# A change to a kernel

A Trainium2 kernel in raw Bass. Each change is traced through the code before it is run; then its result is given, and at the end why.

## The inputs

From the reference program:

~~~python
kernel_name = 'mk_perceiver_d2_seqx_r8_e2c65c'
~~~

The reference program's inputs, by name, type and shape:

~~~text
x: float32 [4, 128, 128]
ctx_1024: float32 [4, 2048, 128]
L0_xattn_Wq: float32 [128, 128]
L0_xattn_bq: float32 [128]
L0_xattn_Wk: float32 [128, 128]
L0_xattn_bk: float32 [128]
L0_xattn_Wv: float32 [128, 128]
L0_xattn_bv: float32 [128]
L0_xattn_Wo: float32 [128, 128]
L0_xattn_bo: float32 [128]
L0_attn_W_in: float32 [128, 512]
L0_attn_conv_w: float32 [256, 1, 4]
L0_attn_conv_b: float32 [256]
L0_attn_W_x: float32 [256, 40]
L0_attn_W_dt: float32 [8, 256]
L0_attn_b_dt: float32 [256]
L0_attn_A_log: float32 [256, 16]
L0_attn_D: float32 [256]
L0_attn_W_out: float32 [256, 128]
L0_ffn_w_gate: float32 [512, 128]
L0_ffn_w_up: float32 [512, 128]
L0_ffn_w_down: float32 [128, 512]
L1_xattn_Wg: float32 [128, 128]
L1_xattn_bg: float32 [128]
L1_xattn_Wo: float32 [128, 128]
L1_xattn_bo: float32 [128]
L1_attn_w_qkv: float32 [384, 128]
L1_attn_w_proj: float32 [128, 128]
L1_attn_b_proj: float32 [128]
L1_attn_rel_bias_table: float32 [32, 16]
L1_ffn_W1: float32 [512, 128]
L1_ffn_b1: float32 [512]
L1_ffn_W2: float32 [128, 512]
L1_ffn_b2: float32 [128]
~~~

## The kernel

This version passes the check below. Parts that the changes do not touch are left out, as marked.

~~~python
from contextlib import ExitStack
import concourse.bass as bass
from concourse import mybir
ALU = mybir.AluOpType
ACT = mybir.ActivationFunctionType
F32 = mybir.dt.float32
BF16 = mybir.dt.bfloat16
AX = mybir.AxisListType.X
P = 128
NB = 4
D = 128
T = NB * P
NH, HD = 16, 8
HG = 4
NG = NH // HG
KEYS = 2048
NC = KEYS // P
DH = 2
NS = 16
DTR = 8
CONV = 4
INNER = 512
IC = INNER // P
NDA = 4
# ... lines 25 to 42 stand in the diff
        out[name] = (at, at + width)
        at += width
    return out, at
def two_layers(nc, early, cols, late, rows, ctx_T, ctx, out):
    st = ExitStack()
    with st:
        def sb(name, shape, dt=F32):
            return st.enter_context(nc.sbuf_tensor(name, shape, dt))
        def sem(name):
            return st.enter_context(nc.semaphore(name))
        ea, n_early = places(EARLY)
        co, n_cols = places(COLS)
# ... lines 55 to 58 left out
        rows_sb = sb("rows_sb", [P, len(ROWS), D])
        def E(name):
            return early_sb[:, ea[name][0]:ea[name][1]]
        def C(name, i=0, n=1):
            return cols_sb[:, co[name][0] + i:co[name][0] + i + n]
        def L(name):
            return late_sb[:, la[name][0]:la[name][1]]
        def row(name):
            return rows_sb[:, ROWS.index(name), :]
# ... lines 68 to 74 stand in the diff
        X = [E("x").rearrange("p (b d) -> p b d", b=NB)]
        X += [sb(f"x{i}", [P, NB, D])[:, :, :] for i in range(1, 7)]
        xb = sb("xb", [P, NB, D])
# ... lines 78 to 81 left out
        xn = sb("xn", [P, NB, D])
        xn_T = sb("xn_T", [P, T])
        ones = sb("ones", [P, P])
        eps_col = sb("eps_col", [P, 1])
# ... lines 86 to 99 stand in the diff
        def turn(branch, shape, dt=F32, at=None):
            size = 1
            for n in shape:
                size *= n
            words = size if dt == F32 else size // 2
            at = used.get(branch, 0) if at is None else at
            used[branch] = at + words
            assert used[branch] <= REGION, (branch, used[branch])
            flat = region[:, at:at + words]
            if dt != F32:
# ... lines 110 to 119 stand in the diff
        delta = turn("ssm", [DH, T])
        du = turn("ssm", [DH, T])
        a_neg = sb("a_neg", [P, DH, NS])
        loop_at = used["ssm"]
        conv = turn("ssm", [DH, 2, T])
        sp = turn("ssm", [DH, 3, T])
        bc_rest = turn("ssm", [T])
        dt_low = turn("ssm", [T])
        state = turn("ssm", [3, T], at=loop_at)
        c_sb = turn("ssm", [2, T])
        read = turn("ssm", [3, T])
        y1 = turn("ssm", [DH, T])
        y2 = turn("ssm", [DH, T])
# ... lines 133 to 140 stand in the diff
        w_diag = sb("w_diag", [2, 2])
        q_abs = sb("q_abs", [P, NB])
        q_step = sb("q_step", [P, NB])
# ... lines 144 to 147 left out
        q_rnd = turn("swiglu", [NB, D])
        xq = sb("xq", [P, NB, D], BF16)
        xq_T = sb("xq_T", [P, T], BF16)
        sw = turn("swiglu", [2, INNER])
        hid = turn("swiglu", [2, INNER])
# ... lines 153 to 155 left out
        h_mul = sb("h_mul", [P, NB])
        h_out = sb("h_out", [P, NB])
        h_rnd = turn("swiglu", [2, INNER])
# ... lines 159 to 165 stand in the diff
        top_c = sb("top_c", [P, NB])
        shift = sb("shift", [P, NB])
        part_sum = sb("part_sum", [P, NB, 4])
        sums = sb("sums", [P, NB])
        inv = sb("inv", [P, NB])
# ... lines 171 to 176 stand in the diff
        rng = sb("rng", [P, 2, 2])
        zs = sb("zs", [P, 2, 8])
        t1 = turn("mlp", [NB, D])
        t2 = turn("mlp", [NB, D])
        h_T = turn("mlp", [IC, T])
        h_ext = sb("h_ext", [P, 2, IC])
        h_r1 = turn("mlp", [IC, T])
        h_r2 = turn("mlp", [2, T])
        h_q = turn("mlp", [IC, T], BF16)
# ... lines 186 to 196 stand in the diff
            g_ps g_sb g_scores c_gate_ps c_gate row_max shift p2 p2T p2T_sb mix mix_sb fin
            ext ext_ps ext_diag rng zs xq8 xq8T xq8T_sb hid_ps hid_sb h_round h_q down8""".split()
        S = {n: sem("s_" + n) for n in names}
        ctx_T_in = [sem(f"s_ctx_T_in{b}") for b in range(NB)]
        ctx_in = [sem(f"s_ctx_in{b}") for b in range(NB)]
        def done(ins, name):
            return ins.then_inc(S[name], 1)
        block = st.enter_context(nc.Block())
        @block.sync
        def _(sp_):
            sp_.dma_start(early_sb[:, :], early).then_inc(S["early_in"], 16)
# ... lines 208 to 216 stand in the diff
            sp_.wait_ge(S["bias_sb"], 1)
# ... lines 218 to 223 stand in the diff
                sp_.wait_ge(S["x_ready"], 5 * NB + b + 1)
                sp_.dma_start(out[b], X[6][:, b, :]).then_inc(S["stored"], 16)
            sp_.wait_ge(S["stored"], 16 * NB)
        @block.gpsimd
        def _(pool):
            steps = [0]
            def link(ins):
                done(ins, "pool_step")
# ... lines 232 to 239 stand in the diff
                pool.wait_ge(S["rows_in"], 16)
                if i:
                    pool.wait_ge(S["x_ready"], NB * i)
                else:
# ... lines 244 to 249 stand in the diff
            for i, name in enumerate(w_names):
                top_q = 1.0 if i < 3 else 127.0
                link(pool.tensor_scalar(w_tmp[:, 0, :], L(name), w_inv[:, i:i + 1], ROUND, ALU.mult, ALU.add))
                link(pool.tensor_scalar(w_tmp[:, 1, :], w_tmp[:, 0, :], -ROUND, top_q, ALU.add, ALU.min))
                done(pool.tensor_scalar(wq[i][:, :], w_tmp[:, 1, :], -top_q, None, ALU.max), "w_quant")
            for k in range(NS * DH):
# ... lines 256 to 260 left out
                done(pool.tensor_tensor(read[:, k % 3, :], state[:, k % 3, :], c_sb[:, n % 2, :], ALU.mult), "read")
            add_bias(3, "bo1", 1)
            add_bias(4, "b_proj", 2)
            add_bias(5, "b2", 3)
        @block.scalar
        def _(act):
            steps = [0]
            def link(ins):
                done(ins, "act_step")
                steps[0] += 1
                act.wait_ge(S["act_step"], steps[0])
            def rsqrt_var(i):
                act.wait_ge(S["ln_mv"], NB * (i + 1))
                link(act.activation(lnv[:, :], mv[:, :, 1], ACT.Ln, bias=eps_col[:, :]))
                done(act.activation(rstd[:, :], lnv[:, :], ACT.Exp, scale=-0.5), "ln_rstd")
# ... lines 276 to 305 stand in the diff
            act.wait_ge(S["early_in"], 16)
            done(act.activation(ident_b[:, :], ident, ACT.Copy), "consts")
# ... lines 308 to 320 stand in the diff
                                    ACT.Copy), "xi_sb")
            act.wait_ge(S["res_ps"], DH)
            for hf in range(DH):
                done(act.activation(gate[:, hf, :], bank[2 + hf][:, :], ACT.Silu), "gate_sb")
            for hf in range(DH):
                act.wait_ge(S["conv"], hf + 1)
                done(act.activation(u[:, hf, :], conv[:, hf, 1, :], ACT.Silu, bias=C("conv_b", hf)), "u")
            act.preload_act_table_set("natural_log_exp_and_others")
            act.wait_ge(S["dbc_ps"], 1)
            done(act.activation(dt_low[96:96 + DTR, :], bank[6][96:96 + DTR, :], ACT.Copy), "dt_sb")
            done(act.activation(bc_parts[:, :], bank[6][0:3 * BC, :], ACT.Copy), "bc_hi")
            for hf in range(DH):
                act.wait_ge(S["dt_ps"], hf + 1)
                done(act.activation(sp[:, hf, 0, :], bank[4 + hf][:, :], ACT.Identity, bias=C("b_dt", hf)), "sp_z")
                act.wait_ge(S["sp_z"], hf + 1)
                link(act.activation(sp[:, hf, 1, :], sp[:, hf, 0, :], ACT.Abs))
                link(act.activation(sp[:, hf, 2, :], sp[:, hf, 1, :], ACT.Exp, scale=-1.0))
# ... lines 338 to 340 left out
            for k in range(NS * DH):
# ... lines 342 to 350 left out
                src = delta[:, hf, :].rearrange("p (b t) -> p b t", b=NB)[:, :, 1:]
# ... lines 352 to 357 left out
            for b in range(NB + 1):
# ... lines 359 to 364 left out
                if b >= 1:
# ... lines 366 to 369 left out
                    done(act.activation(hq_T[:, c % 2].rearrange("p c t -> p (c t)"),
                                        bank[5 + c % 2][:, 0:256].bitcast(BF16), ACT.Copy), "hqT_sb")
# ... lines 372 to 375 left out
            done(act.activation(g_T[:, :], bank[6][:, :], ACT.Copy), "g_sb")
            for b in range(NB):
                act.wait_ge(S["shift"], b + 1)
                for g in range(4):
                    if b >= 2:
                        act.wait_ge(S["p2T"], 4 * (b - 2) + g + 1)
                    done(act.activation(p2[:, b % 2, g, :], bank[g][:, :], ACT.Exp, bias=shift[:, b:b + 1],
                                        accum_out=part_sum[:, b, g:g + 1]), "p2")
                act.wait_ge(S["mix"], 4 * (b + 1))
                if b >= 2:
                    act.wait_ge(S["fin"], b - 1)
                done(act.activation(mix_T[:, b % 2, :], bank[6][:, (b % 2) * P:(b % 2) * P + P], ACT.Copy), "mix_sb")
# ... lines 388 to 394 stand in the diff
            act.wait_ge(S["xq8T"], 1)
            done(act.activation(xq_T[:, :], bank[7][:, 0:256].bitcast(BF16), ACT.Copy), "xq8T_sb")
            act.wait_ge(S["zs"], 1)
            for c in range(IC):
                act.wait_ge(S["hid_ps"], c + 1)
                done(act.activation(h_T[:, c, :], bank[c][:, :], ACT.Gelu, scale=zs[:, 0, 5:6],
                                    bias=C("b1", c)), "hid_sb")
            act.wait_ge(S["zs"], 2)
            for c in range(IC):
                done(act.activation(h_r1[:, c, :], h_T[:, c, :], ACT.Identity, scale=zs[:, 1, 1:2], bias=round_col[:, :]),
                     "h_round")
        @block.vector
        def _(dve):
            steps = [0]
            def link(ins):
                done(ins, "dve_step")
                steps[0] += 1
                dve.wait_ge(S["dve_step"], steps[0])
            def layer_norm(i):
                if i:
                    dve.wait_ge(S["x_ready"], NB * i)
                else:
                    dve.wait_ge(S["early_in"], 16)
                for b in range(NB):
                    link(dve.bn_stats(stats[:, b, :], X[i][:, b, :]))
                for b in range(NB):
                    done(dve.bn_aggr(mv[:, b, :], stats[:, b, :]), "ln_mv")
                dve.wait_ge(S["ln_mv"], NB * (i + 1))
                dve.wait_ge(S["ln_rstd"], i + 1)
# ... lines 424 to 483 stand in the diff
                for j in range(HG):
                    if ph == 0:
                        ins = dve.tensor_scalar(q_heads[:, j, :], bank[6][:, :], C("bq"), C("head_mask", j),
                                                ALU.add, ALU.mult)
                    else:
                        ins = dve.tensor_scalar(q_heads[:, j, :], bank[6][:, :], C("head_mask", j), None, ALU.mult)
                done(ins, "q_heads")
            def range_of_all(i, pair):
                dve.wait_ge(S["ext_ps"], 2 * i + 1)
                link(dve.tensor_reduce(ext_row[:, i:i + 1], bank[7][0:2, 384:512], AX, ALU.max))
                done(dve.tensor_scalar(ext_diag[:, i, :], ident[0:2, 0:2], ext_row[:, i:i + 1], None, ALU.mult), "ext_diag")
                dve.wait_ge(S["ext_ps"], 2 * i + 2)
                link(dve.tensor_copy(rng[:, i, :], bank[7][:, 256:258]))
            def affine_scale(i, w):
                z = zs[:, i, :]
                link(dve.tensor_tensor(z[:, 6:7], rng[:, i, 0:1], rng[:, i, 1:2], ALU.add))
                link(dve.tensor_scalar(z[:, 0:1], z[:, 6:7], INV255, 1e-8, ALU.mult, ALU.max))
                link(dve.reciprocal(z[:, 1:2], z[:, 0:1]))
                link(dve.tensor_tensor(z[:, 5:6], z[:, 0:1], w_scale[:, w:w + 1], ALU.mult))
                link(dve.tensor_scalar(z[:, 7:8], rng[:, i, 1:2], z[:, 1:2], ROUND, ALU.mult, ALU.add))
                link(dve.tensor_scalar(z[:, 6:7], z[:, 7:8], -ROUND, -128.0, ALU.add, ALU.add))
                link(dve.tensor_scalar(z[:, 2:3], z[:, 6:7], -128.0, 127.0, ALU.max, ALU.min))
                link(dve.tensor_scalar(z[:, 3:4], z[:, 2:3], -1.0, ROUND - 128.0, ALU.mult, ALU.add))
                done(dve.tensor_scalar(z[:, 4:5], z[:, 2:3], -1.0, ROUND + 127.0, ALU.mult, ALU.add), "zs")
                dve.wait_ge(S["zs"], i + 1)
            done(dve.memset(eps_col[:, :], EPS), "ones_set")
            dve.wait_ge(S["ones_set"], 2)
# ... lines 511 to 532 stand in the diff
                acc = [conv[:, hf, j, :].rearrange("p (b t) -> p b t", b=NB) for j in range(2)]
                link(dve.tensor_scalar(acc[0], taps[0], C("conv_w", hf * CONV), None, ALU.mult))
                link(dve.scalar_tensor_tensor(acc[1], taps[1], C("conv_w", hf * CONV + 1), acc[0], ALU.mult, ALU.add))
                link(dve.scalar_tensor_tensor(acc[0], taps[2], C("conv_w", hf * CONV + 2), acc[1], ALU.mult, ALU.add))
                done(dve.scalar_tensor_tensor(acc[1], taps[3], C("conv_w", hf * CONV + 3), acc[0], ALU.mult, ALU.add),
# ... lines 538 to 571 left out
                link(dve.scalar_tensor_tensor(y1[:, hf, :], u[:, hf, :], C("d_skip", hf), bank[6 + hf][:, :],
                                              ALU.mult, ALU.add))
# ... lines 574 to 576 left out
                done(dve.tensor_tensor(X[2][:, b, :], bank[b][:, 0:P], X[1][:, b, :], ALU.add), "x_ready")
# ... lines 578 to 586 left out
            dve.wait_ge(S["w_scaled"], 1)
# ... lines 588 to 625 left out
            def finish_gated(b):
                dve.wait_ge(S["p2"], 4 * b + 4)
                link(dve.tensor_reduce(sums[:, b:b + 1], part_sum[:, b, :], AX, ALU.add))
                link(dve.reciprocal(inv[:, b:b + 1], sums[:, b:b + 1]))
                dve.wait_ge(S["fin"], b + 1)
                dve.wait_ge(S["xb_ready"], 2)
                done(dve.scalar_tensor_tensor(X[4][:, b, :], bank[7][:, 128 + (b % 2) * P:256 + (b % 2) * P],
                                              inv[:, b:b + 1], xb[:, b, :], ALU.mult, ALU.add), "x_ready")
# ... lines 634 to 642 left out
                    maxima(b + 1)
                finish_gated(b)
# ... lines 645 to 652 stand in the diff
            flat = xn[:, :, :].rearrange("p b d -> p (b d)")
            link(dve.tensor_reduce(ext[:, 0, 0:1], flat, AX, ALU.max))
            done(dve.tensor_reduce(ext[:, 0, 1:2], flat, AX, ALU.min, negate=True), "ext")
            range_of_all(0, ext)
            affine_scale(0, 3)
            link(dve.tensor_scalar(t1[:, :, :], xn[:, :, :], zs[:, 0, 1:2], ROUND, ALU.mult, ALU.add))
            link(dve.tensor_scalar(t2[:, :, :], t1[:, :, :], zs[:, 0, 3:4], zs[:, 0, 4:5], ALU.max, ALU.min))
            done(dve.tensor_scalar(xq[:, :, :], t2[:, :, :], -ROUND, None, ALU.add), "xq8")
            for c in range(IC):
                dve.wait_ge(S["hid_sb"], c + 1)
                link(dve.tensor_reduce(h_ext[:, 0, c:c + 1], h_T[:, c, :], AX, ALU.max))
                link(dve.tensor_reduce(h_ext[:, 1, c:c + 1], h_T[:, c, :], AX, ALU.min, negate=True))
            done(dve.tensor_reduce(ext[:, 1, :], h_ext[:, :, :], AX, ALU.max), "ext")
            range_of_all(1, ext)
            affine_scale(1, 4)
            for c in range(IC):
                dve.wait_ge(S["h_round"], c + 1)
                link(dve.tensor_scalar(h_r2[:, c % 2, :], h_r1[:, c, :], zs[:, 1, 3:4], zs[:, 1, 4:5], ALU.max, ALU.min))
                done(dve.tensor_scalar(h_q[:, c, :], h_r2[:, c % 2, :], -ROUND, None, ALU.add), "h_q")
            dve.wait_ge(S["xb_ready"], 4)
            for b in range(NB):
                dve.wait_ge(S["down8"], b + 1)
                done(dve.scalar_tensor_tensor(X[6][:, b, :], bank[4 + b][:, 0:D], zs[:, 1, 5:6], xb[:, b, :],
                                              ALU.mult, ALU.add), "x_ready")
        @block.tensor
        def _(pe):
            def mm(dst, lhsT, rhs, start=True, stop=True):
                return pe.matmul(dst, lhsT, rhs, start=start, stop=stop)
            def turn_xn(i, n):
                for b in range(NB):
                    pe.wait_ge(S["xn"], NB * i + b + 1)
                    ins = pe.transpose(bank[7][:, b * P:b * P + P], xn[:, b, :], ident)
                done(ins, "xnT")
                pe.wait_ge(S["xnT_sb"], n + 1)
# ... lines 687 to 771 stand in the diff
                done(mm(bank[hf][:, :], L("w_in")[:, hf * P:hf * P + P], xn_T[:, :]), "xi_ps")
            for hf in range(DH):
                done(mm(bank[2 + hf][:, :], L("w_in")[:, (2 + hf) * P:(3 + hf) * P], xn_T[:, :]), "res_ps")
            for hf in range(DH):
                pe.wait_ge(S["u"], hf + 1)
                ins = mm(bank[6][0:DBC, :], L("w_x")[:, hf * DBC:(hf + 1) * DBC], u[:, hf, :], hf == 0, hf == DH - 1)
            done(ins, "dbc_ps")
            pe.wait_ge(S["dt_sb"], 1)
            for hf in range(DH):
                done(mm(bank[4 + hf][:, :], L("w_dt")[96:96 + DTR, hf * P:hf * P + P], dt_low[96:96 + DTR, :]), "dt_ps")
# ... lines 782 to 814 left out
            pe.wait_ge(S["w_quant"], 5)
            def down(b):
                pe.wait_ge(S["hqT_sb"], b + 1)
                if b >= 2:
                    pe.wait_ge(S["x_ready"], 2 * NB + b - 1)
# ... lines 820 to 866 left out
            for b in range(NB):
# ... lines 868 to 881 left out
                if b >= 1:
                    pe.wait_ge(S["x_ready"], 3 * NB + b)
# ... lines 884 to 892 left out
            pe.wait_ge(S["q_heads"], 2)
            pe.wait_ge(S["v_sb"], NB + 1)
# ... lines 895 to 915 left out
def buckets():
# ... lines 917 to 925 left out
    hot[b, np.arange(2 * P)] = 1.0
    return hot
def packed(inputs):
    import numpy as np
    a = {k: np.asarray(v) for k, v in inputs.items()}
    def rows_of(m, at=0):
        out = np.zeros((P, m.shape[1]), np.float32)
        out[at:at + m.shape[0]] = m
        return out
    def by_chunk(m):
        return m.reshape(-1, P, m.shape[1]).transpose(1, 0, 2).reshape(P, -1)
    def col(v):
        return v.reshape(-1, P).T
    head_mask = np.zeros((P, HG), np.float32)
    one_hot = np.zeros((P, BC), np.float32)
    for p in range(P):
# ... lines 942 to 953 stand in the diff
    late = {"w_in": a["L0_attn_W_in"], "w_x": by_chunk(w_x), "w_dt": rows_of(a["L0_attn_W_dt"], 96),
            "w_out": by_chunk(a["L0_attn_W_out"]), "w_gateT": a["L0_ffn_w_gate"].T, "w_upT": a["L0_ffn_w_up"].T,
# ... lines 956 to 962 stand in the diff
        "cols": np.ascontiguousarray(np.concatenate([cols[n] for n, _ in COLS], 1)),
        "late": np.ascontiguousarray(np.concatenate([late[n] for n, _ in LATE], 1)),
        "rows": np.ascontiguousarray(np.concatenate(rows)),
        "ctx_T": np.ascontiguousarray(context.reshape(NB, P, NC, D).transpose(0, 3, 2, 1)),
        "ctx": np.ascontiguousarray(context),
    }
def kernel(**inputs):
# ... lines 970 to 973 left out
    args = [nc.dram_tensor(n, a.shape, mybir.dt.from_np(a.dtype), kind="ExternalInput").ap() for n, a in arrays.items()]
    out = nc.dram_tensor("out", (NB, P, D), F32, kind="ExternalOutput").ap()
# ... lines 976 to 978 left out
~~~

## The check

Each version is built for the chip and then run in the instruction-level simulator with its race detector on. The run must end, and the outputs must be finite and agree with the reference within bounds. A version can fail by a data race, a semaphore race, a deadlock, NaN or inf, wrong values, a read of memory that it has not written, or a refusal by the build. The simulator fills memory that was never written with NaN and refuses most reads of bytes that still belong to an earlier tile.

## Change 1, to the kernel above

~~~diff
--- before.py
+++ after.py
@@ -25,18 +25,19 @@
 NBUCKET = 32
 EPS = 1e-5
 REGION = 14400
+LOWEST = -3.4e38
 ROUND = 12582912.0
 INV255 = 1.0 / 255.0
 INV127 = 1.0 / 127.0
 BC = 2 * NS
 DBC = 3 * BC + DTR
-EARLY = [("x", T), ("ident", P), ("wqT", D), ("wkv", NH * 2 * HD), ("woT", D)]
-COLS = [("bq", 1), ("bk", 1), ("head_mask", HG), ("conv_w", DH * CONV), ("conv_b", DH), ("b_dt", DH), ("d_skip", DH),
+EARLY = [("x", T), ("ident", P), ("wqT", D), ("wkT", D), ("wvT", D), ("woT", D), ("head_rows", D)]
+COLS = [("bq", 1), ("bk", 1), ("bv", 1), ("head_mask", HG), ("conv_w", DH * CONV), ("conv_b", DH), ("b_dt", DH), ("d_skip", DH),
         ("a_log", DH * NS), ("b1", IC), ("bg", 1), ("one_hot", BC)]
 LATE = [("w_in", 4 * P), ("w_x", DH * DBC), ("w_dt", DH * P), ("w_out", DH * D), ("w_gateT", INNER),
         ("w_upT", INNER), ("w_downT", INNER), ("w1T", INNER), ("w2T", INNER), ("wgT", D), ("wo1", D),
         ("wqkvT", 3 * D), ("w_projT", D), ("bias_table", NH), ("bias_hot", 2 * P)]
-ROWS = ["bv", "bo0", "bo1", "b_proj", "b2"]
+ROWS = ["bo0", "bo1", "b_proj", "b2"]
 def places(fields):
     at, out = 0, {}
     for name, width in fields:
@@ -68,7 +69,6 @@
         ident = E("ident")
         ctx_T_sb = sb("ctx_T_sb", [P, NB, NC, P])
         ctx_sb = sb("ctx_sb", [P, NB, NC, D])
-        rel_bias = sb("rel_bias", [P, NH, P])
         bias_vec = sb("bias_vec", [NH, 2 * P])
         REL = 2 * P - 1
         bias_dram = nc.dram_tensor("bias_scratch", (NH, P * (REL + 2)), F32)
@@ -86,14 +86,16 @@
         round_col = sb("round_col", [P, 1])
         ident_b = sb("ident_b", [P, P], BF16)
         one_hot_b = sb("one_hot_b", [P, BC], BF16)
-        k_tok = sb("k_tok", [P, D])
-        k_T = [sb(f"k_T{i}", [P, NB, P]) for i in range(2)]
-        v_one = [sb(f"v_one{i}", [P, NB, NH, HD + 1]) for i in range(2)]
+        v_T = sb("v_T", [P, P])
+        k_T = sb("k_T", [P, NB, P])
+        v_heads = sb("v_heads", [P, NB, HG, NG, HG, HD])
         neg_max = sb("neg_max", [P, 4, HG])
+        top4 = sb("top4", [P, HG])
         probs = sb("probs", [P, 3, HG, P])
-        probs_T = sb("probs_T", [P, 2, HG, P])
+        row_sum = sb("row_sum", [P, 2, NH])
         inv_sum = sb("inv_sum", [P, 2, NH])
-        attn = sb("attn", [P, 2, NH, HD])
+        inv_T = sb("inv_T", [NH, P])
+        o_T = sb("o_T", [P, P])
         attn_T = sb("attn_T", [P, 2, P])
         region = sb("region", [P, REGION])
         used = {}
@@ -110,10 +112,11 @@
                 flat = flat.bitcast(dt)
             if len(shape) == 1:
                 return flat
-            names = "abcd"[:len(shape)]
+            names = "abcdef"[:len(shape)]
             return flat.rearrange(f"p ({' '.join(names)}) -> p {' '.join(names)}", **dict(zip(names, shape)))
         decay = turn("ssm", [NDA, T])
         xi = turn("ssm", [DH, NB, CONV - 1 + P])
+        wz = turn("heads", [2, HG, NG, HG, HD], at=used["ssm"])
         u = turn("ssm", [DH, T])
         gate = turn("ssm", [DH, T])
         bc_parts = sb("bc_parts", [3 * BC, T], BF16)
@@ -133,8 +136,9 @@
         w_red = sb("w_red", [P, 5])
         w_scale = sb("w_scale", [P, 5])
         w_inv = sb("w_inv", [P, 5])
-        w_tmp = turn("weights", [2, INNER], at=loop_at)
-        q_heads = turn("heads", [HG, T], at=loop_at + 2 * INNER)
+        w_tmp = sb("w_tmp", [P, 2, INNER])
+        q_heads = turn("heads", [HG, T], at=loop_at + 1024)
+        probs_T = turn("heads", [2 * NG, HG, P])
         w_names = ["w_gateT", "w_upT", "w_downT", "w1T", "w2T"]
         wq = [sb(f"wq_{n}", [P, INNER], BF16) for n in w_names]
         w_pair = sb("w_pair", [2, 1])
@@ -159,7 +163,6 @@
         hq = turn("swiglu", [2, INNER], BF16)
         hq_T = turn("swiglu", [2, IC, P], BF16)
         biased = turn("self", [3, HG, P])
-        g_T = sb("g_T", [P, T])
         c_gate = sb("c_gate", [P, NB])
         row_max = sb("row_max", [P, NB, 4])
         top = sb("top", [P, NB])
@@ -171,6 +174,8 @@
         p2 = turn("gated", [2, 4, 512])
         p2_T = turn("gated", [2, 4, P])
         mix_T = turn("gated", [2, P])
+        g_T = turn("gated", [T])
+        rel_bias = turn("gated", [NH, P])
         ext = sb("ext", [P, 2, 2])
         ext_row = sb("ext_row", [2, 2])
         ext_diag = sb("ext_diag", [2, 2, 2])
@@ -186,11 +191,11 @@
         bank = [st.enter_context(nc.psum_tensor(f"bank{i}", [P, 512], F32)) for i in range(8)]
         names = """early_in cols_in late_in rows_in bias_out bias_in stored
             consts ones_set act_step dve_step pool_step
-            w_red w_tot w_pair w_diag w_all w_scaled w_quant
+            w_red w_diag w_all w_scaled w_quant
             bias_vec bias_sb
             ln_mv ln_rstd xn xnT xnT_sb x_ready xb_ready
-            q_ps q_heads kv_ps k_tok kT_ps kT_sb v_sb
-            scores biased neg_max probs probs_T_ps probs_T_sb pv attn attnT_ps attnT_sb proj
+            q_ps q_heads wz kv_ps kT_sb vT_sb v_tok_ps v_sb
+            scores biased neg_max probs probs_T_ps probs_T_sb pv inv_sum invT_ps invT_sb spread_ps o_sb attn proj
             xi_ps xi_sb conv u res_ps gate_sb dbc_ps bc_hi bc_rest bc_parts dt_sb dt_ps sp_z sp_exp delta du a_neg pads
             b_ps c_ps c_sb decay drive state read y y2 out_ps
             xq q_gate xqT xqT_sb gate_ps up_ps silu hid hq hqT hqT_sb down
@@ -208,9 +213,10 @@
             sp_.dma_start(cols_sb[:, :], cols).then_inc(S["cols_in"], 16)
             sp_.dma_start(rows_sb[:, :, :].rearrange("p r d -> p (r d)"),
                           rows.partition_broadcast(P)).then_inc(S["rows_in"], 16)
-            sp_.dma_start(ctx_T_sb[:, 0, :, :], ctx_T[0]).then_inc(ctx_T_in[0], 16)
+            for b in range(2):
+                sp_.dma_start(ctx_T_sb[:, b, :, :], ctx_T[b]).then_inc(ctx_T_in[b], 16)
             sp_.dma_start(late_sb[:, :], late).then_inc(S["late_in"], 16)
-            for b in range(1, NB):
+            for b in range(2, NB):
                 sp_.dma_start(ctx_T_sb[:, b, :, :], ctx_T[b]).then_inc(ctx_T_in[b], 16)
             for b in range(NB):
                 sp_.dma_start(ctx_sb[:, b, :, :], ctx[b].rearrange("(p r) d -> p r d", r=NC)).then_inc(ctx_in[b], 16)
@@ -218,6 +224,7 @@
             skewed = bass.AP(bias_dram, 0, [[P * (REL + 2), NH], [REL + 2, P], [1, REL]])
             sp_.dma_start(skewed, bias_vec[:, None, 0:REL].to_broadcast([NH, P, REL])).then_inc(S["bias_out"], 16)
             sp_.wait_ge(S["bias_out"], 16)
+            sp_.wait_ge(S["x_ready"], 2 * NB)
             by_query = bass.AP(bias_dram, P - 1, [[REL + 1, P], [P * (REL + 2), NH], [1, P]])
             sp_.dma_start(rel_bias[:, :, :], by_query).then_inc(S["bias_in"], 16)
             for b in range(NB):
@@ -232,8 +239,8 @@
                 steps[0] += 1
                 pool.wait_ge(S["pool_step"], steps[0])
             done(pool.memset(ones[:, :], 1.0), "ones_set")
-            for i in range(2):
-                done(pool.memset(v_one[i][:, :, :, HD:HD + 1], 1.0), "pads")
+            link(pool.memset(wz[:, :, :, :, :, :].rearrange("p i j g k d -> p (i j g k d)"), 0.0))
+            done(pool.memset(v_heads[:, :, :, :, :, :].rearrange("p b j g k d -> p (b j g k d)"), 0.0), "pads")
             done(pool.memset(xi[:, :, :, 0:CONV - 1], 0.0), "pads")
             done(pool.memset(decay[:, :, 0:T:P], 0.0), "pads")
             def add_bias(i, name, n):
@@ -244,6 +251,11 @@
                     pool.wait_ge(S["early_in"], 16)
                 done(pool.tensor_tensor(xb[:, :, :], X[i], row(name)[:, None, :].to_broadcast([P, NB, D]), ALU.add),
                      "xb_ready")
+            pool.wait_ge(S["early_in"], 16)
+            for i, name in enumerate(("wkT", "wvT")):
+                for j in range(HG):
+                    done(pool.tensor_copy(wz[:, i, j, :, j, :],
+                                          E(name).rearrange("p (g k d) -> p g k d", g=NG, k=HG)[:, :, j, :]), "wz")
             add_bias(0, "bo0", 0)
             pool.wait_ge(S["late_in"], 16)
             pool.wait_ge(S["w_scaled"], 1)
@@ -276,30 +288,35 @@
             def copy_xn_T(n):
                 act.wait_ge(S["xnT"], n + 1)
                 done(act.activation(xn_T[:, :], bank[7][:, :], ACT.Copy), "xnT_sb")
+            def keys_values(v):
+                act.wait_ge(S["kv_ps"], v + 1)
+                done(act.activation(k_T[:, v, :], bank[6][:, 0:P], ACT.Identity, bias=C("bk")), "kT_sb")
+                done(act.activation(v_T[:, :], bank[6][:, P:2 * P], ACT.Identity, bias=C("bv")), "vT_sb")
             def attention(ph):
-                for t in range(4 * NB + 7):
-                    if ph == 0 and t % NG == 0 and t // NG < NB:
-                        v = t // NG
-                        act.wait_ge(S["kT_ps"], v + 1)
-                        done(act.activation(k_T[0][:, v, :], bank[6][:, 256:384], ACT.Identity,
-                                            bias=C("bk")), "kT_sb")
+                for t in range(4 * NB + 6):
                     if t < 4 * NB:
                         w = ph * 16 + t
+                        v, g = w // NG, t % NG
                         act.wait_ge(S["neg_max"], w + 1)
                         if w >= 3:
                             act.wait_ge(S["probs_T_ps"], w - 2)
+                        if g == 0 and v >= 2:
+                            act.wait_ge(S["inv_sum"], v - 1)
                         src = bank[t % 3][:, :].rearrange("p (h k) -> p h k", h=HG) if ph == 0 else biased[:, t % 3]
-                        for h in range(HG):
-                            ins = act.activation(probs[:, w % 3, h, :], src[:, h, :], ACT.Exp,
-                                                 bias=neg_max[:, w % 4, h:h + 1])
+                        for j in range(HG):
+                            h = HG * g + j
+                            ins = act.activation(probs[:, w % 3, j, :], src[:, j, :], ACT.Exp,
+                                                 bias=neg_max[:, w % 4, j:j + 1],
+                                                 accum_out=row_sum[:, v % 2, h:h + 1])
                         done(ins, "probs")
-                    if t >= 8 and t % NG == 0 and (t - 8) // NG < NB:
-                        v = ph * NB + (t - 8) // NG
-                        act.wait_ge(S["attnT_ps"], v + 1)
-                        if v >= 2:
-                            act.wait_ge(S["proj"], v - 1)
-                        at = 0
-                        done(act.activation(attn_T[:, v % 2, :], bank[7][:, at:at + P], ACT.Copy), "attnT_sb")
+                    if ph == 0 and t % NG == 2 and t // NG + 1 < NB:
+                        keys_values(t // NG + 1)
+                    if t >= 6 and t % NG == 2:
+                        v = ph * NB + (t - 6) // NG
+                        act.wait_ge(S["pv"], v + 1)
+                        if v >= 1:
+                            act.wait_ge(S["attn"], v)
+                        done(act.activation(o_T[:, :], bank[5][:, 0:P], ACT.Copy), "o_sb")
             act.preload_act_table_set("natural_log_exp_and_others")
             act.wait_ge(S["cols_in"], 16)
             done(act.activation(one_hot_b[:, :], C("one_hot", 0, BC), ACT.Copy), "consts")
@@ -308,13 +325,14 @@
             act.wait_ge(S["ones_set"], 2)
             rsqrt_var(0)
             copy_xn_T(0)
+            keys_values(0)
             attention(0)
             link(act.activation(sp[:, 0, 0, 0:DH * NS], C("a_log", 0, DH * NS), ACT.Exp))
             done(act.activation(a_neg[:, :, :].rearrange("p a n -> p (a n)"), sp[:, 0, 0, 0:DH * NS], ACT.Copy,
                                 scale=-1.0), "a_neg")
             rsqrt_var(1)
             copy_xn_T(1)
-            act.wait_ge(S["pads"], 4)
+            act.wait_ge(S["pads"], 3)
             for hf in range(DH):
                 act.wait_ge(S["xi_ps"], hf + 1)
                 done(act.activation(xi[:, hf, :, CONV - 1:], bank[hf][:, :].rearrange("p (b t) -> p b t", b=NB),
@@ -388,7 +406,7 @@
             rsqrt_var(4)
             copy_xn_T(3)
             act.wait_ge(S["kv_ps"], NB + 1)
-            done(act.activation(k_T[1][:, :, :].rearrange("p b k -> p (b k)"), bank[5][:, :], ACT.Copy), "kT_sb")
+            done(act.activation(k_T[:, :, :].rearrange("p b k -> p (b k)"), bank[5][:, :], ACT.Copy), "kT_sb")
             attention(1)
             rsqrt_var(5)
             act.preload_act_table_set("gelu_and_others")
@@ -424,60 +442,87 @@
                 for b in range(NB):
                     done(dve.tensor_scalar(xn[:, b, :], X[i][:, b, :], mv[:, b, 0:1], rstd[:, b:b + 1],
                                            ALU.subtract, ALU.mult), "xn")
+            def place_values(b, src):
+                src = src.rearrange("p (g j d) -> p g j d", g=NG, j=HG)
+                for j in range(HG):
+                    ins = dve.tensor_copy(v_heads[:, b, j, :, j, :], src[:, :, j, :])
+                return ins
+            def keys_values(v):
+                dve.wait_ge(S["v_tok_ps"], v + 1)
+                done(place_values(v, bank[6][:, 2 * P:3 * P]), "v_sb")
+            def weight_steps():
+                dve.wait_ge(S["late_in"], 16)
+                for i, name in enumerate(w_names):
+                    done(dve.tensor_reduce(w_red[:, i:i + 1], L(name), AX, ALU.add if i < 3 else ALU.max,
+                                           apply_absolute_value=True), "w_red")
+                dve.wait_ge(S["bias_vec"], 1)
+                done(dve.tensor_copy(bias_vec[:, :], bank[6][0:NH, 2 * P:4 * P]), "bias_sb")
+                link(dve.tensor_reduce(w_pair[:, :], bank[6][0:2, P:2 * P], AX, ALU.max))
+                link(dve.tensor_scalar(w_scale[:, 0:3], bank[6][:, 0:3], 1.0 / (INNER * D), 1e-5, ALU.mult, ALU.max))
+                done(dve.tensor_scalar(w_diag[:, :], ident[0:2, 0:2], w_pair[:, 0:1], None, ALU.mult), "w_diag")
+                dve.wait_ge(S["w_all"], 1)
+                link(dve.tensor_scalar(w_scale[:, 3:5], bank[6][:, 8:10], INV127, 1e-8, ALU.mult, ALU.max))
+                done(dve.reciprocal(w_inv[:, :], w_scale[:, :]), "w_scaled")
             def attention(ph):
                 i_out = 1 if ph == 0 else 5
-                for t in range(4 * NB + 7):
-                    if ph == 0 and t % NG == 0 and t // NG < NB:
-                        v = t // NG
-                        dve.wait_ge(S["kv_ps"], v + 1)
-                        kv = bank[6][:, 0:NH * 2 * HD].rearrange("p (h e) -> p h e", h=NH)
-                        if v >= 1:
-                            dve.wait_ge(S["kT_ps"], v)
-                        done(dve.tensor_copy(k_tok[:, :].rearrange("p (h e) -> p h e", h=NH), kv[:, :, 0:HD]), "k_tok")
-                        dve.wait_ge(S["rows_in"], 16)
-                        dve.wait_ge(S["pads"], 2)
-                        done(dve.tensor_tensor(v_one[0][:, v, :, 0:HD], kv[:, :, HD:2 * HD],
-                                               row("bv").rearrange("p (h e) -> p h e", h=NH), ALU.add), "v_sb")
-                    if t >= 7 and t % NG == 3 and (t - 7) // NG < NB:
+                for t in range(4 * NB + 6):
+                    if t >= 7 and t % NG == 3:
                         v = ph * NB + (t - 7) // NG
-                        dve.wait_ge(S["pv"], 4 * v + 4)
-                        o = bank[5][:, 0:NH * (HD + 1)].rearrange("p (h e) -> p h e", h=NH)
-                        link(dve.reciprocal(inv_sum[:, v % 2, :], o[:, :, HD]))
+                        dve.wait_ge(S["o_sb"], v + 1)
+                        dve.wait_ge(S["spread_ps"], v + 1)
                         if v >= 2:
-                            dve.wait_ge(S["attnT_ps"], v - 1)
-                        done(dve.tensor_tensor(attn[:, v % 2], o[:, :, 0:HD],
-                                               inv_sum[:, v % 2, :, None].to_broadcast([P, NH, HD]), ALU.mult), "attn")
+                            dve.wait_ge(S["proj"], v - 1)
+                        done(dve.tensor_tensor(attn_T[:, v % 2, :], o_T[:, :], bank[7][:, P:2 * P], ALU.mult), "attn")
+                    if t >= 9 and t % NG == 1:
+                        b = (t - 9) // NG
+                        v = ph * NB + b
+                        dve.wait_ge(S["proj"], v + 1)
+                        dve.wait_ge(S["xb_ready"], 1 if ph == 0 else 3)
+                        done(dve.tensor_tensor(X[i_out][:, b, :], bank[7][:, 2 * P:3 * P], xb[:, b, :], ALU.add),
+                             "x_ready")
                     if t < 4 * NB:
                         w = ph * 16 + t
                         b, g = t // NG, t % NG
                         dve.wait_ge(S["scores"], w + 1)
                         src = bank[t % 3][:, :].rearrange("p (h k) -> p h k", h=HG)
-                        if ph == 1:
+                        if ph == 0:
+                            if w >= 4:
+                                dve.wait_ge(S["probs"], w - 3)
+                            done(dve.tensor_reduce(neg_max[:, w % 4, :], src, AX, ALU.max, negate=True), "neg_max")
+                        else:
                             dve.wait_ge(S["bias_in"], 16)
-                            if t >= 3:
-                                dve.wait_ge(S["probs"], w - 2)
-                            done(dve.tensor_tensor(biased[:, t % 3], src, rel_bias[:, HG * g:HG * g + HG, :], ALU.add),
-                                 "biased")
+                            dve.wait_ge(S["probs"], w - 2)
+                            for j in range(HG):
+                                ins = dve.tensor_tensor_reduce(biased[:, t % 3, j, :], src[:, j, :],
+                                                               rel_bias[:, HG * g + j, :], 1.0, LOWEST,
+                                                               ALU.add, ALU.max, top4[:, j:j + 1])
+                            done(ins, "biased")
                             dve.wait_ge(S["biased"], t + 1)
-                            src = biased[:, t % 3]
-                        if w >= 4:
-                            dve.wait_ge(S["probs"], w - 3)
-                        done(dve.tensor_reduce(neg_max[:, w % 4, :], src, AX, ALU.max, negate=True), "neg_max")
+                            done(dve.tensor_scalar(neg_max[:, w % 4, :], top4[:, :], -1.0, None, ALU.mult), "neg_max")
+                            dve.wait_ge(S["neg_max"], w + 1)
                     if 0 <= t - 2 < 4 * NB:
                         w = ph * 16 + t - 2
                         dve.wait_ge(S["probs_T_ps"], w + 1)
-                        if w >= 2:
-                            dve.wait_ge(S["pv"], w - 1)
-                        done(dve.tensor_copy(probs_T[:, w % 2].rearrange("p h k -> p (h k)"), bank[3 + w % 2][:, :]),
-                             "probs_T_sb")
-                    if t >= 10 and t % NG == 2 and (t - 10) // NG < NB:
-                        b = (t - 10) // NG
-                        v = ph * NB + b
-                        dve.wait_ge(S["proj"], v + 1)
-                        dve.wait_ge(S["xb_ready"], 1 if ph == 0 else 3)
-                        at = P
-                        done(dve.tensor_tensor(X[i_out][:, b, :], bank[7][:, at:at + P], xb[:, b, :], ALU.add),
-                             "x_ready")
+                        if w // NG >= 2:
+                            dve.wait_ge(S["pv"], w // NG - 1)
+                        done(dve.tensor_copy(probs_T[:, w % (2 * NG)].rearrange("p h k -> p (h k)"),
+                                             bank[3 + w % 2][:, :]), "probs_T_sb")
+                    if t % NG == 0 and 4 <= t <= 4 * NB:
+                        v = ph * NB + (t - 4) // NG
+                        dve.wait_ge(S["probs"], 4 * v + 4)
+                        if v >= 2:
+                            dve.wait_ge(S["invT_ps"], v - 1)
+                        done(dve.reciprocal(inv_sum[:, v % 2, :], row_sum[:, v % 2, :]), "inv_sum")
+                    if t % NG == 1 and 5 <= t <= 4 * NB + 1:
+                        v = ph * NB + (t - 5) // NG
+                        dve.wait_ge(S["invT_ps"], v + 1)
+                        if v >= 1:
+                            dve.wait_ge(S["spread_ps"], v)
+                        done(dve.tensor_copy(inv_T[:, :], bank[7][0:NH, 0:P]), "invT_sb")
+                    if ph == 0 and t % NG == 3 and t // NG + 1 < NB:
+                        keys_values(t // NG + 1)
+                    if ph == 0 and t == 3 * NG + 2:
+                        weight_steps()
             def queries(ph):
                 dve.wait_ge(S["q_ps"], ph + 1)
                 dve.wait_ge(S["cols_in"], 16)
@@ -511,22 +556,10 @@
             link(dve.memset(round_col[:, :], ROUND))
             layer_norm(0)
             queries(0)
-            dve.wait_ge(S["late_in"], 16)
-            for i, name in enumerate(w_names):
-                done(dve.tensor_reduce(w_red[:, i:i + 1], L(name), AX, ALU.add if i < 3 else ALU.max,
-                                       apply_absolute_value=True), "w_red")
-            dve.wait_ge(S["w_tot"], 1)
-            link(dve.tensor_reduce(w_pair[:, :], bank[4][0:2, P:2 * P], AX, ALU.max))
-            link(dve.tensor_scalar(w_scale[:, 0:3], bank[4][:, 0:3], 1.0 / (INNER * D), 1e-5, ALU.mult, ALU.max))
-            done(dve.tensor_scalar(w_diag[:, :], ident[0:2, 0:2], w_pair[:, 0:1], None, ALU.mult), "w_diag")
-            dve.wait_ge(S["w_all"], 1)
-            link(dve.tensor_scalar(w_scale[:, 3:5], bank[4][:, 8:10], INV127, 1e-8, ALU.mult, ALU.max))
-            done(dve.reciprocal(w_inv[:, :], w_scale[:, :]), "w_scaled")
-            dve.wait_ge(S["bias_vec"], 1)
-            done(dve.tensor_copy(bias_vec[:, :], bank[3][0:NH, 0:2 * P]), "bias_sb")
+            dve.wait_ge(S["pads"], 1)
+            keys_values(0)
             attention(0)
             layer_norm(1)
-            dve.wait_ge(S["w_quant"], 5)
             for hf in range(DH):
                 dve.wait_ge(S["xi_sb"], hf + 1)
                 taps = [xi[:, hf, :, j:j + P] for j in range(CONV)]
@@ -645,8 +678,9 @@
             layer_norm(4)
             queries(1)
             dve.wait_ge(S["kv_ps"], NB + 2)
-            done(dve.tensor_copy(v_one[1][:, :, :, 0:HD],
-                                 bank[0][:, :].rearrange("p (b h e) -> p b h e", b=NB, h=NH)), "v_sb")
+            for b in range(NB):
+                ins = place_values(b, bank[0][:, b * P:b * P + P])
+            done(ins, "v_sb")
             attention(1)
             layer_norm(5)
             dve.wait_ge(S["xn"], 6 * NB)
@@ -687,85 +721,87 @@
             def keys_values(v):
                 pe.wait_ge(ctx_T_in[v], 16)
                 if v >= 1:
-                    pe.wait_ge(S["kT_sb"], v)
                     pe.wait_ge(S["v_sb"], v)
-                wkv = E("wkv").rearrange("p (h e) -> p h e", h=NH)
-                for h in range(NH):
-                    ins = mm(bank[6][:, h * 2 * HD:(h + 1) * 2 * HD], ctx_T_sb[:, v, h, :], wkv[:, h, :])
+                for i in range(2):
+                    for j in range(HG):
+                        for g in range(NG):
+                            ins = mm(bank[6][32 * g:32 * g + 32, i * P:i * P + P],
+                                     wz[:, i, j, g].rearrange("p k d -> p (k d)"),
+                                     ctx_T_sb[:, v, HG * g + j, :], j == 0, j == HG - 1)
                 done(ins, "kv_ps")
-            def keys_T(v):
-                pe.wait_ge(S["k_tok"], v + 1)
-                pe.wait_ge(S["v_sb"], v + 1)
-                done(pe.transpose(bank[6][:, 256:384], k_tok[:, :], ident), "kT_ps")
+            def turn_values(v):
+                pe.wait_ge(S["kT_sb"], v + 1)
+                pe.wait_ge(S["vT_sb"], v + 1)
+                done(pe.transpose(bank[6][:, 2 * P:3 * P], v_T[:, :], ident), "v_tok_ps")
+            def weight_steps():
+                pe.wait_ge(S["late_in"], 16)
+                pe.wait_ge(S["ones_set"], 2)
+                pe.wait_ge(S["w_red"], 5)
+                mm(bank[6][:, 0:3], ones[:, :], w_red[:, 0:3])
+                pe.transpose(bank[6][0:2, P:2 * P], w_red[:, 3:5], ident)
+                done(mm(bank[6][0:NH, 2 * P:4 * P], L("bias_table")[0:NBUCKET, :], L("bias_hot")[0:NBUCKET, :]), "bias_vec")
+                pe.wait_ge(S["w_diag"], 1)
+                done(mm(bank[6][:, 8:10], ones[0:2, :], w_diag[:, :]), "w_all")
             def attention(ph):
                 w_o = E("woT") if ph == 0 else L("w_projT")
-                for t in range(4 * NB + 7):
-                    if ph == 0 and t % NG == 0 and t // NG < NB:
-                        keys_T(t // NG)
+                for t in range(4 * NB + 6):
                     if t < 4 * NB:
                         b, g = t // NG, t % NG
-                        w = ph * 16 + t
                         pe.wait_ge(S["kT_sb"], b + 1 if ph == 0 else NB + 1)
                         if t >= 3:
                             pe.wait_ge(S["probs" if ph == 0 else "biased"], t - 2)
                         for j in range(HG):
                             ins = mm(bank[t % 3][:, j * P:j * P + P],
                                      q_heads[32 * g:32 * g + 32, j, b * P:b * P + P],
-                                     k_T[ph][32 * g:32 * g + 32, b, :])
+                                     k_T[32 * g:32 * g + 32, b, :])
                         done(ins, "scores")
-                        if ph == 0 and g == 0 and b + 1 < NB:
-                            keys_values(b + 1)
+                    if ph == 0 and t % NG == 1 and t // NG + 1 < NB:
+                        keys_values(t // NG + 1)
+                    if ph == 0 and t % NG == 3 and t // NG + 1 < NB:
+                        turn_values(t // NG + 1)
                     if 0 <= t - 2 < 4 * NB:
                         w = ph * 16 + t - 2
                         pe.wait_ge(S["probs"], w + 1)
                         if w >= 2:
                             pe.wait_ge(S["probs_T_sb"], w - 1)
-                        for h in range(HG):
-                            ins = pe.transpose(bank[3 + w % 2][:, h * P:h * P + P], probs[:, w % 3, h, :], ident)
+                        for j in range(HG):
+                            ins = pe.transpose(bank[3 + w % 2][:, j * P:j * P + P], probs[:, w % 3, j, :], ident)
                         done(ins, "probs_T_ps")
-                    if 0 <= t - 3 < 4 * NB:
-                        w = ph * 16 + t - 3
-                        b, g = (t - 3) // NG, (t - 3) % NG
+                    if t % NG == 1 and 5 <= t <= 4 * NB + 1:
+                        b = (t - 5) // NG
                         v = ph * NB + b
-                        pe.wait_ge(S["probs_T_sb"], w + 1)
-                        if g == 0:
-                            pe.wait_ge(S["v_sb"], b + 1 if ph == 0 else NB + 1)
-                            if v >= 1:
-                                pe.wait_ge(S["attn"], v)
+                        pe.wait_ge(S["inv_sum"], v + 1)
+                        if b >= 1:
+                            pe.wait_ge(S["x_ready"], (0 if ph == 0 else 4 * NB) + b)
+                        done(pe.transpose(bank[7][0:NH, 0:P], inv_sum[:, v % 2, :], ident), "invT_ps")
+                    if t % NG == 2 and t >= 6:
+                        b = (t - 6) // NG
+                        v = ph * NB + b
+                        pe.wait_ge(S["probs_T_sb"], 4 * v + 4)
+                        pe.wait_ge(S["v_sb"], b + 1 if ph == 0 else NB + 1)
+                        if v >= 1:
+                            pe.wait_ge(S["o_sb"], v)
                         for j in range(HG):
-                            h = HG * g + j
-                            at = h * (HD + 1)
-                            ins = mm(bank[5][:, at:at + HD + 1], probs_T[:, w % 2, j, :], v_one[ph][:, b, h, :])
+                            for g in range(NG):
+                                ins = mm(bank[5][32 * g:32 * g + 32, 0:P],
+                                         v_heads[:, b, j, g].rearrange("p k d -> p (k d)"),
+                                         probs_T[:, (4 * v + g) % (2 * NG), j, :], j == 0, j == HG - 1)
                         done(ins, "pv")
-                    if t >= 8 and t % NG == 0 and (t - 8) // NG < NB:
+                        pe.wait_ge(S["invT_sb"], v + 1)
+                        done(mm(bank[7][:, P:2 * P], E("head_rows")[0:NH, :], inv_T[:, :]), "spread_ps")
+                    if t % NG == 0 and t >= 8:
                         v = ph * NB + (t - 8) // NG
                         pe.wait_ge(S["attn"], v + 1)
-                        b = v - ph * NB
-                        if b >= 1:
-                            pe.wait_ge(S["x_ready"], (0 if ph == 0 else 4 * NB) + b)
-                        at = 0
-                        done(pe.transpose(bank[7][:, at:at + P], attn[:, v % 2].rearrange("p h e -> p (h e)"), ident),
-                             "attnT_ps")
-                    if t >= 9 and t % NG == 1 and (t - 9) // NG < NB:
-                        b = (t - 9) // NG
-                        v = ph * NB + b
-                        pe.wait_ge(S["attnT_sb"], v + 1)
-                        at = P
-                        done(mm(bank[7][:, at:at + P], attn_T[:, v % 2, :], w_o), "proj")
+                        done(mm(bank[7][:, 2 * P:3 * P], attn_T[:, v % 2, :], w_o), "proj")
+                    if ph == 0 and t == 3 * NG + 2:
+                        weight_steps()
             pe.wait_ge(S["early_in"], 16)
             turn_xn(0, 0)
             done(mm(bank[6][:, :], E("wqT"), xn_T[:, :]), "q_ps")
-            pe.wait_ge(S["late_in"], 16)
-            pe.wait_ge(S["ones_set"], 2)
-            pe.wait_ge(S["w_red"], 5)
-            mm(bank[4][:, 0:3], ones[:, :], w_red[:, 0:3])
-            done(pe.transpose(bank[4][0:2, P:2 * P], w_red[:, 3:5], ident), "w_tot")
-            done(mm(bank[3][0:NH, 0:2 * P], L("bias_table")[0:NBUCKET, :], L("bias_hot")[0:NBUCKET, :]), "bias_vec")
-            pe.wait_ge(S["w_diag"], 1)
-            done(mm(bank[4][:, 8:10], ones[0:2, :], w_diag[:, :]), "w_all")
             pe.wait_ge(S["q_heads"], 1)
+            pe.wait_ge(S["wz"], 2 * HG)
             keys_values(0)
-            pe.wait_ge(S["bias_sb"], 1)
+            turn_values(0)
             attention(0)
             turn_xn(1, 1)
             for hf in range(DH):
@@ -942,12 +978,15 @@
         head_mask[p, p // HD % HG] = HD ** -0.5
         if p < 3 * BC:
             one_hot[p, p % BC] = 1.0
-    wkv = np.concatenate([a["L0_xattn_Wk"].T.reshape(D, NH, HD), a["L0_xattn_Wv"].T.reshape(D, NH, HD)], 2)
+    head_rows = np.zeros((P, D), np.float32)
+    for h in range(NH):
+        head_rows[h, h * HD:(h + 1) * HD] = 1.0
     w_x = a["L0_attn_W_x"]
     w_x = np.concatenate([w_x[:, DTR:]] * 3 + [w_x[:, :DTR]], 1)
     early = {"x": a["x"].transpose(1, 0, 2).reshape(P, T), "ident": np.eye(P, dtype=np.float32),
-             "wqT": a["L0_xattn_Wq"].T, "wkv": wkv.reshape(D, -1), "woT": a["L0_xattn_Wo"].T}
-    cols = {"bq": col(a["L0_xattn_bq"]), "bk": col(a["L0_xattn_bk"]), "head_mask": head_mask,
+             "wqT": a["L0_xattn_Wq"].T, "wkT": a["L0_xattn_Wk"].T, "wvT": a["L0_xattn_Wv"].T,
+             "woT": a["L0_xattn_Wo"].T, "head_rows": head_rows}
+    cols = {"bq": col(a["L0_xattn_bq"]), "bk": col(a["L0_xattn_bk"]), "bv": col(a["L0_xattn_bv"]), "head_mask": head_mask,
             "conv_w": by_chunk(a["L0_attn_conv_w"].reshape(DH * P, CONV)), "conv_b": col(a["L0_attn_conv_b"]),
             "b_dt": col(a["L0_attn_b_dt"]), "d_skip": col(a["L0_attn_D"]), "a_log": by_chunk(a["L0_attn_A_log"]),
             "b1": col(a["L1_ffn_b1"]), "bg": col(a["L1_xattn_bg"]), "one_hot": one_hot}
@@ -956,7 +995,7 @@
             "w_downT": by_chunk(a["L0_ffn_w_down"].T), "w1T": a["L1_ffn_W1"].T, "w2T": by_chunk(a["L1_ffn_W2"].T),
             "wgT": a["L1_xattn_Wg"].T, "wo1": a["L1_xattn_Wo"], "wqkvT": a["L1_attn_w_qkv"].T,
             "w_projT": a["L1_attn_w_proj"].T, "bias_table": rows_of(a["L1_attn_rel_bias_table"]), "bias_hot": buckets()}
-    rows = [a[n] for n in ("L0_xattn_bv", "L0_xattn_bo", "L1_xattn_bo", "L1_attn_b_proj", "L1_ffn_b2")]
+    rows = [a[n] for n in ("L0_xattn_bo", "L1_xattn_bo", "L1_attn_b_proj", "L1_ffn_b2")]
     context = a["ctx_1024"]
     return {
         "early": np.ascontiguousarray(np.concatenate([early[n] for n, _ in EARLY], 1)),
~~~

### Trace

1. Inventory, in diff order.
 - Constants and fields: `LOWEST`; EARLY swaps `wkv` for `wkT`, `wvT` and adds `head_rows`; COLS gains `bv`; ROWS loses it.
 - Buffers: `k_tok`, `v_one` and `attn` go. `v_T`, `v_heads`, `row_sum`, `inv_T`, `o_T` and `top4` come, and `k_T` becomes single.
 - Region: `wz`, an 8-slot `probs_T`, `g_T` and `rel_bias` move in; `w_tmp` moves out.
 - Semaphores: `wz`, `vT_sb`, `v_tok_ps`, `inv_sum`, `invT_*`, `spread_ps` and `o_sb` replace several names.
 - Sync: `ctx_T[1]` loads earlier, and `rel_bias` waits for `x_ready` 8.
 - Pool: memsets of `wz` and `v_heads`, then the `wz` copies.
 - ACT, DVE and PE: new attention pipelines; the weight steps move to t=14 in bank 6; the DVE wait on `w_quant` goes.
 - Host packing follows.

2. Region words. `decay` is 0..2048 and `xi` 2048..3096, so `wz` (1024) is 3096..4120, which is also `u`. `gate` ends at 5144, `delta` at 6168, `du` at 7192 = `loop_at`. `q_heads` is 8216..10264 and `probs_T` (8·4·128 = 4096) is 10264..14360, against `REGION` 14400. The assert holds. Outside the region, 14 KiB per partition or so is added (`v_heads` 8, `w_tmp` 4) and more than 22 KiB freed.

3. Who shares those words? `u` is written after ACT has left `attention(0)`, where it waited on `kv_ps` 4, the last read of `wz`. `sp[:, 0, 0, 0:32]` lies at 9240, inside `q_heads`; ACT writes it after `neg_max` 16, hence after `scores` 16. `conv` (7192..9240) follows `layer_norm(1)`, which needs `x_ready` 4. The removed `w_quant` wait protected `w_tmp` against `conv`; `w_tmp` now has its own tensor, so nothing is lost.

4. `rel_bias`: `p2` 4096, `p2_T` 1024, `mix_T` 256 and `g_T` 512 put it at 5888..7936, if no left-out line adds to `gated`. It overlaps `delta`, `du` and `state`, all consumed before `x_ready` 8, on which the DMA waits. The swiglu buffers live at that time sum to 512+1024+1024+1024+512+512 = 4608 in the printed lines; a left-out one cannot be counted. In phase 1, `biased` is 0..1536 and `q_heads` starts at 8216: disjoint.

5. Key projection. For each i, the loop runs j, then g, into `bank[6][32 * g:32 * g + 32, ...]` with `j == 0` as start. Do the four open groups clear each other's bits? The Trainium skill's PSUM page makes the cleared region bank by written quadrant, and the groups are in four quadrants. The i=1 starts come when all i=0 groups are complete. `wz` has only block k=j nonzero, so partition 32g+8j+d receives head 4g+j, as before. The zero blocks are written by the linked memset, and PE waits for `wz` 8 = 2·4 copies.

6. Bank 6 cycle. kv(0) → ACT copies (`kT_sb`, `vT_sb`) → transpose (`v_tok_ps`) → DVE (`v_sb` 1) → kv(1) at t=1, which waits `v_sb` 1. ACT takes v=1 at t=2, PE turns it at t=3, DVE places it at t=3, and `scores` at t=4 wait `kT_sb` 2. Middle and last trips are t=5/6/7 and t=9/10/11. `v_T` is rewritten only after `kv_ps` v+1, itself behind `v_sb` v. No cycle.

7. Weight steps at t=14 reuse bank 6. PE waited only `v_sb` 3 for pv(2); can DVE still be reading values 3? PE waits `w_red` 5 before the first matmul, and those reductions stand after `keys_values(3)` on DVE. DVE's three reads precede `w_diag`, which PE awaits before columns 8:10. Before this point PE needs `probs_T_sb` 12 (DVE t=13) and `invT_sb` 3 (DVE t=13); DVE needs `scores` 15 and `probs_T_ps` 13, issued earlier at t=14. Both arrive.

8. Softmax sums. Each `Exp` writes its own `row_sum` column; the increment is on the fourth, and ACT is FIFO. DVE reads after `probs` 4v+4. ACT at v=2 waits `inv_sum` 1 before reusing slot 0. At w=16, v=4 it waits `inv_sum` 3. The slot is protected.

9. Bank 7, v=0: invT at PE t=5, DVE copy, spread at t=6 behind `invT_sb` 1, DVE multiply at t=7, proj at t=8 behind `attn` 1, DVE add at t=9. The next invT at t=9 waits `x_ready` 1, and DVE's add stands first in its t=9. The last values: attn at t=19, proj at t=20, add at t=21, inside range 22. In phase 1 the count 16+b matches. Every PE write follows the previous reader.

10. Value product. pv accumulates over j by quadrant into bank 5 from `probs_T` slot (4v+g)%8; it waits `probs_T_sb` 4v+4 and `o_sb` v. DVE refilling slot 0 at w=8 (t=10) waits `pv` 1, issued at PE t=6. `o_T` waits `attn` v; `attn_T` waits `proj` v-1; `inv_T` waits `spread_ps` v. The output is channels by queries, and `head_rows` expands 16 inverses to 128 channels, so the normalisation matches. Correct algebra.

11. Phase 1: `v_heads` is rewritten under `v_sb` 5 and `k_T` under `kT_sb` 5, after phase 0 readers. Off-diagonal blocks keep their zeros. `tensor_tensor_reduce` takes one PSUM and one SBUF input, which is allowed; `LOWEST` is within fp32. `top4` is read after `biased` t+1 and rewritten after `neg_max` w+1. `biased` slot reuse waits `probs` w-2. The Trainium skill does not state this instruction's argument order; the call reads consistently as scale, initial value, two ops, accumulator.

12. Counts: `pads` has three increments (`v_heads`, `xi`, `decay`), matching ACT's wait of 3; DVE's wait of 1 covers the first, and all come from Pool in order. Host `rows` and `bv` follow the new orders.

13. Nothing printed fails. The riskiest new access is the `rel_bias` DMA into shared words, closed by `sp_.wait_ge(S["x_ready"], 2 * NB)` and the offset 5888; some doubt stays over left-out swiglu sizes and the new reduction call. A pass is the forecast.

Verdict before the run: it passes the check (chance of passing: 79 in 100).

### Result

The version passed the check.

## Why change 1 passed

A near version deadlocked:

~~~text
DeadlockException: Deadlock detected!
simulate(): machine quiescent with 8 timeline(s) still parked — deadlock:
  Core 0: DVE waits for ACT, ACT waits for DVE.
  Core 0: DVE is stuck at I-954 (EventSemaphore, just before kernel.py:515): s_probs (Sem137) is 16 and must be >= 20. ACT I-629 (Activation, kernel.py:308) would add 1, but comes 139 instructions after I-395, where ACT is stuck; 15 more instructions would add to it.
  Core 0: ACT is stuck at I-395 (Activation, kernel.py:286): s_ln_mv (Sem119) is 4 and must be >= 8. DVE I-971 (BNStatsAggregate, kernel.py:439) would add 1, but comes 10 instructions after I-954, where DVE is stuck; 19 more instructions would add to it.
[cut]
~~~

From that version to this one:

~~~diff
--- before.py
+++ after.py
@@ -508,5 +508,5 @@
                         done(dve.tensor_copy(probs_T[:, w % (2 * NG)].rearrange("p h k -> p (h k)"),
                                              bank[3 + w % 2][:, :]), "probs_T_sb")
-                    if t % NG == 0 and t >= 4:
+                    if t % NG == 0 and 4 <= t <= 4 * NB:
                         v = ph * NB + (t - 4) // NG
                         dve.wait_ge(S["probs"], 4 * v + 4)
@@ -514,5 +514,5 @@
                             dve.wait_ge(S["invT_ps"], v - 1)
                         done(dve.reciprocal(inv_sum[:, v % 2, :], row_sum[:, v % 2, :]), "inv_sum")
-                    if t % NG == 1 and t >= 5:
+                    if t % NG == 1 and 5 <= t <= 4 * NB + 1:
                         v = ph * NB + (t - 5) // NG
                         dve.wait_ge(S["invT_ps"], v + 1)
@@ -768,5 +768,5 @@
                             ins = pe.transpose(bank[3 + w % 2][:, j * P:j * P + P], probs[:, w % 3, j, :], ident)
                         done(ins, "probs_T_ps")
-                    if t % NG == 1 and t >= 5:
+                    if t % NG == 1 and 5 <= t <= 4 * NB + 1:
                         b = (t - 5) // NG
                         v = ph * NB + b
~~~

The place that could break most easily is the tail of the new attention loop. It runs `for t in range(4 * NB + 6)`, so t reaches 21, while each phase has only four views.

The added line `if t % NG == 0 and 4 <= t <= 4 * NB:` admits t = 4, 8, 12, 16. In phase 0 the last trip has v = 3 and waits for `probs` 16, exactly what ACT supplies there.

The near version had only `t >= 4`, so t = 20 gave v = 4 and `dve.wait_ge(S["probs"], 4 * v + 4)` asked for 20. The message shows this: `s_probs` is 16 and must be >= 20. The missing increments belong to ACT's phase 1. ACT is parked at I-395, with `s_ln_mv` at 4 and 8 required, which is `rsqrt_var(1)`. That needs DVE's `layer_norm(1)`, placed after I-954, where DVE is parked. Each engine waits for the other.

The bound `4 * NB + 1` on the transpose steps does the same at t = 21, where PE would wait for `inv_sum` 5 and DVE for `invT_ps` 5. Fixing only the first condition would likely still hang (not run).

The deciding rule comes from the code: a wait may not need an increment that stands behind itself. The message confirms it.

On a chip. No chip run of this version is shown, and a pass in the simulator leaves that open.

The trace in hindsight. The forecast was right. 

Steps 8 and 9 came nearest to the deciding point but did not settle it. Step 8 checked slot reuse up to w=16; step 9 ran the last trips of attn, proj and add (t=19, 20, 21). No step ran the reciprocal or the inverse transpose at t=20 and t=21, where the upper bounds exclude v = 4. The pass was therefore forecast without closing the riskiest tail.

Recounted and confirmed: region end 14360, `rel_bias` at 5888..7936, swiglu 4608, `inv_sum` waits 1 and 3, `pads` 3.

Step 4 rested on left-out lines and step 11 on a guessed argument order. The result settles both for the simulator only.

To carry over. When stages of a software-pipelined loop get different lags, run every stage's condition through the drain trips and check that its last index stays within the phase. A lower bound alone can wait for the next phase's increments, which stand behind that very wait.
